# A change to a kernel

A Trainium2 kernel in raw Bass. Each change is traced through the code before it is run; then its result is given, and at the end why.

## The inputs

The reference program's inputs, by name, type and shape:

~~~text
r_price: float32 [2048]
r_x_cat: int32 [26, 2048]
L0_rec_emb_tables: float32 [26, 12500, 64]
L0_rec_Wp: float32 [1, 64]
L0_rec_bp: float32 [64]
L0_rec_W1: float32 [64, 128]
L0_rec_b1: float32 [128]
L0_rec_W2: float32 [128, 64]
L0_rec_b2: float32 [64]
L0_rec_Wt1: float32 [415, 256]
L0_rec_bt1: float32 [256]
L0_rec_Wt2: float32 [256, 1]
L0_rec_bt2: float32 [1]
~~~

## The kernel

This version passes the check below.

~~~python
from contextlib import ExitStack
import concourse.bass as bass
from concourse import mybir
FIELDS, VOCAB, BATCH, D = 26, 12500, 2048, 64
BM1, BM2, TM1 = 128, 64, 256
P = 128
TILES = BATCH // P
SLOTS = FIELDS + 1
PAD = 32
QUAD = 32
GROUP = P // QUAD
HALF = P // 2
UNITS = 2
UNIT = HALF // UNITS
GROUPS = HALF // GROUP
ROUNDS = 4
RG = GROUPS // ROUNDS
SLABS = -(-SLOTS // GROUP)
BANK = 512
CHUNKS = [(0, 8), (8, 16), (16, 24), (24, 26)]
WARM = {TILES - 2: (0, 12, 4, 1, 1), TILES - 1: (0, 7, 3, 1, 1)}
TO_GRAM, TO_TOP = 4, 5
NPAIR = SLOTS * (SLOTS - 1) // 2
ROW = FIELDS * D
WP, BP, B1, B2, BT1, WT2, BT2 = 0, 1, 2, 3, 4, 6, 8
CONSTS = 9
def rec_kernel(nc, price, x_cat, table, consts, w1, w2, wt1_pairs, wt1_dense, out):
    fp32, i32, u32 = mybir.dt.float32, mybir.dt.int32, mybir.dt.uint32
    ALU, ACT = mybir.AluOpType, mybir.ActivationFunctionType
    with ExitStack() as ctx:
        def sb(name, shape, dt=fp32):
            return ctx.enter_context(nc.sbuf_tensor(name, shape, dt))
        def pb(name, shape):
            return ctx.enter_context(nc.psum_tensor(name, shape, fp32))
        def sem(name):
            return ctx.enter_context(nc.semaphore(name))
        raw_idx = sb("raw_idx", [P, TILES * FIELDS], i32)
        field_base = sb("field_base", [P, FIELDS], i32)
        last_base = sb("last_base", [P, FIELDS], i32)
        wrap = sb("wrap", [P, TILES * FIELDS])
        wrapped = sb("wrapped", [P, TILES * FIELDS])
        clamped = sb("clamped", [P, TILES * FIELDS])
        row_idx = sb("row_idx", [P, TILES * FIELDS], u32)
        gathered = sb("gathered", [P, TILES * ROW])
        feats = sb("feats", [P, HALF, PAD])
        gram = sb("gram", [P, SLABS * P])
        ident = sb("ident", [P, P])
        price_bc = sb("price_bc", [P, BATCH])
        dense = sb("dense", [D, P])
        hidden = sb("hidden", [BM1, P])
        dense_out = sb("dense_out", [BM2, P])
        top = sb("top", [P, 2 * P])
        scores = sb("scores", [1, BATCH])
        consts_sb = sb("consts_sb", [P, CONSTS])
        w1_sb, w2_sb = sb("w1_sb", [D, BM1]), sb("w2_sb", [BM1, BM2])
        wt1p_sb, wt1d_sb = sb("wt1p_sb", [P, SLABS * TM1]), sb("wt1d_sb", [BM2, TM1])
        def const(col, part=slice(0, P)):
            return consts_sb[part, col:col + 1]
        ps_gram = [pb(f"ps_gram{i}", [P, 2 * BANK]) for i in range(2)]
        ps_trans = [pb(f"ps_trans{i}", [P, BANK]) for i in range(2)]
        ps_mlp = [pb(f"ps_mlp{i}", [P, BANK]) for i in range(2)]
        ps_top = [ps_mlp[m][:, 0:P] for m in range(2)]
        ps_hidden = ps_mlp[0][:, P:2 * P]
        ps_dense_out = ps_mlp[0][0:BM2, 2 * P:3 * P]
        ps_score = ps_mlp[1][0:1, P:2 * P]
        first_idx_loaded = sem("first_idx_loaded")
        idx_loaded = sem("idx_loaded")
        base_made = sem("base_made")
        idx_step = sem("idx_step")
        rows_made = sem("rows_made")
        small_loaded = sem("small_loaded")
        price_loaded = sem("price_loaded")
        pairs_loaded = sem("pairs_loaded")
        ident_zeroed = sem("ident_zeroed")
        ident_made = sem("ident_made")
        feats_zeroed = sem("feats_zeroed")
        chunk_gathered = [sem(f"chunk_gathered{c}") for c in range(len(CHUNKS))]
        chunk_transposed = [sem(f"chunk_transposed{c}") for c in range(len(CHUNKS))]
        trans_evac_dve = sem("trans_evac_dve")
        trans_evac_act = sem("trans_evac_act")
        dense_made = sem("dense_made")
        dense_slot_set = sem("dense_slot_set")
        hidden_summed = sem("hidden_summed")
        hidden_made = sem("hidden_made")
        dense_out_summed = sem("dense_out_summed")
        dense_out_made = sem("dense_out_made")
        gram_done = sem("gram_done")
        gram_evac_dve = sem("gram_evac_dve")
        gram_evac_act = sem("gram_evac_act")
        top_summed = [sem(f"top_summed{m}") for m in range(2)]
        top_made = sem("top_made")
        score_summed = sem("score_summed")
        score_stored = sem("score_stored")
        out_written = sem("out_written")
        rows = table.rearrange("f v d -> (f v) d")
        NC = len(CHUNKS)
        gram_to = gram[:, :].rearrange("p (j h g s) -> p h g j s", j=SLABS, h=2, g=GROUPS, s=GROUP)
        gram_from = [ps[:, :].rearrange("p (h g s j c) -> p h g s j c", h=2, g=RG, s=GROUP, j=PAD // GROUP, c=GROUP)
                     for ps in ps_gram]
        def evacuate_gram(copy, r, quads):
            last = None
            for s in quads:
                for c in range(GROUP):
                    last = copy(gram_to[QUAD * c:QUAD * (c + 1), :, RG * r:RG * (r + 1), :, s],
                                gram_from[r % 2][QUAD * s:QUAD * (s + 1), :, :, s, 0:SLABS, c])
            return last
        def evacuate_chunk(copy, c, q):
            f0, f1 = CHUNKS[c]
            n = (f1 - f0) // 2
            src = ps_trans[c % 2][:, 0:n * P].rearrange("p (k h b) -> p h b k", k=n, h=2)
            for h in range(2):
                last = copy(feats[D * h:D * (h + 1), :, 1 + f0 + q:f1 + q:2], src[D * q:D * (q + 1), h, :, :])
            return last
        def evacuate_unit_chunk(copy, c, kk):
            f0, f1 = CHUNKS[c]
            src = ps_trans[c % 2][:, :].rearrange("p (m q h b) -> p m q h b", m=BANK // P, q=2, h=2)
            for u in range(UNITS):
                slots = [s for s in range(f0 + kk, f1, 2) if s // (FIELDS // 2) == u]
                if not slots:
                    continue
                m0, n, f = (slots[0] - f0) // 2, len(slots), 1 + 2 * (slots[0] % (FIELDS // 2))
                for h in range(2):
                    dst = feats[D * h:D * (h + 1), UNIT * u:UNIT * (u + 1), f:f + 4 * n]
                    dst = dst.rearrange("p b (m r) -> p m r b", r=4)[:, :, 0:2, :]
                    last = copy(dst, src[D * kk:D * (kk + 1), m0:m0 + n, :, h, :])
            return last
        block = ctx.enter_context(nc.Block())
        @block.sync
        def _(sp):
            sp.dma_start(raw_idx[:, 0:FIELDS], x_cat[:, 0:FIELDS]).then_inc(first_idx_loaded, 16)
            sp.dma_start(raw_idx[:, FIELDS:], x_cat[:, FIELDS:]).then_inc(idx_loaded, 16)
            sp.dma_start(price_bc[:, :], price.rearrange("(o b) -> o b", o=1).to_broadcast([P, BATCH])).then_inc(price_loaded, 16)
            sp.dma_start(wt1p_sb[:, :], wt1_pairs).then_inc(pairs_loaded, 16)
            sp.wait_ge(score_stored, TILES + 1)
            sp.dma_start(out.rearrange("(o b) -> o b", o=1), scores[:, :]).then_inc(out_written, 16)
            sp.wait_ge(out_written, 16)
        @block.gpsimd
        def _(pool):
            pool.iota(field_base[:, :], pattern=[[VOCAB, FIELDS]], base=0, channel_multiplier=0).then_inc(base_made, 1)
            for q in range(2):
                pool.wait_ge(base_made, q + 1)
                pool.iota(last_base[HALF * q:HALF * (q + 1), :], pattern=[[0, UNITS], [2 * VOCAB, FIELDS // 2]],
                          base=q * VOCAB, channel_multiplier=0).then_inc(base_made, 1)
            pool.wait_ge(base_made, 3)
            pool.memset(ident[:, :], 0.0).then_inc(ident_zeroed, 1)
            pool.wait_ge(ident_zeroed, 1)
            pool.affine_select(out=ident[:, :], in_=ident[:, :], compare_op=ALU.not_equal, fill=1.0,
                               base=0, pattern=[[-1, P]], channel_multiplier=1).then_inc(ident_made, 1)
            for t in range(TILES):
                if t == 0:
                    pool.wait_ge(rows_made, 1)
                else:
                    pool.wait_ge(rows_made, 3)
                for c, (f0, f1) in enumerate(CHUNKS):
                    if t > 0:
                        pool.wait_ge(chunk_gathered[c], 16 * (f1 - f0) * t)
                    for f in range(f0, f1):
                        at = t * FIELDS + f
                        pool.indirect_dma_start(out=gathered[:, at * D:(at + 1) * D], out_offset=None, in_=rows,
                                                in_offset=bass.IndirectOffsetOnAxis(ap=row_idx[:, at:at + 1], axis=0))\
                            .then_inc(chunk_gathered[c], 16)
        @block.scalar
        def _(act):
            act.dma_start(consts_sb[:, :], consts).then_inc(small_loaded, 16)
            act.dma_start(w1_sb[:, :], w1).then_inc(small_loaded, 16)
            act.dma_start(w2_sb[:, :], w2).then_inc(small_loaded, 16)
            act.dma_start(wt1d_sb[:, :], wt1_dense).then_inc(small_loaded, 16)
            act.wait_ge(small_loaded, 16 * 4)
            act.wait_ge(price_loaded, 16)
            act.wait_ge(feats_zeroed, 1)
            act.sem_inc(trans_evac_act, 2)
            act.sem_inc(gram_evac_act, 2)
            act.sem_inc(score_stored, 1)
            def dense_features(dst, part, first, n, t):
                return nc.scalar.activation(dst, price_bc[part, t * P + first:t * P + first + n], ACT.Identity,
                                            bias=const(BP, part), scale=const(WP, part))
            def odd_fields(c, t, evacuate=evacuate_chunk):
                act.wait_ge(chunk_transposed[c], t + 1)
                evacuate(nc.scalar.copy, c, 1).then_inc(trans_evac_act, 1)
            def gram_round(r, t):
                act.wait_ge(gram_done, ROUNDS * t + r + 1)
                evacuate_gram(nc.scalar.copy, r, (2, 3)).then_inc(gram_evac_act, 1)
            def dense_parts(t):
                dense_features(dense[:, :], slice(0, D), 0, P, t).then_inc(dense_made, 1)
                dense_features(feats[0:D, :, 0], slice(0, D), 0, HALF, t).then_inc(dense_slot_set, 1)
                dense_features(feats[D:P, :, 0], slice(D, P), HALF, HALF, t).then_inc(dense_slot_set, 1)
            def hidden_relu(t):
                act.wait_ge(hidden_summed, t + 1)
                nc.scalar.activation(hidden[:, :], ps_hidden, ACT.Relu, bias=const(B1)).then_inc(hidden_made, 1)
            def dense_out_relu(t):
                act.wait_ge(dense_out_summed, t + 1)
                nc.scalar.activation(dense_out[:, :], ps_dense_out, ACT.Relu, bias=const(B2, slice(0, BM2)))\
                    .then_inc(dense_out_made, 1)
            def top_relu(t):
                act.wait_ge(top_summed[0], t + 1)
                nc.scalar.activation(top[:, 0:P], ps_top[0], ACT.Relu, bias=const(BT1)).then_inc(top_made, 1)
            def store_scores(t):
                act.wait_ge(score_summed, t + 1)
                nc.scalar.activation(scores[:, t * P:(t + 1) * P], ps_score, ACT.Identity,
                                     bias=const(BT2, slice(0, 1))).then_inc(score_stored, 1)
            def tile(t, first=False, next_evacuate=evacuate_chunk):
                dense_parts(t)
                odd_fields(1, t)
                hidden_relu(t)
                odd_fields(2, t)
                dense_out_relu(t)
                odd_fields(3, t)
                if not first:
                    store_scores(t - 1)
                for r in range(ROUNDS):
                    gram_round(r, t)
                odd_fields(0, t + 1, evacuate=next_evacuate)
                top_relu(t)
            odd_fields(0, 0)
            tile(0, first=True)
            for t in range(1, TILES - 2):
                tile(t)
            tile(TILES - 2, next_evacuate=evacuate_unit_chunk)
            t = TILES - 1
            dense_parts(t)
            odd_fields(1, t, evacuate_unit_chunk)
            hidden_relu(t)
            dense_out_relu(t)
            store_scores(t - 1)
            for r in range(ROUNDS // 2):
                gram_round(r, t)
            odd_fields(2, t, evacuate_unit_chunk)
            odd_fields(3, t, evacuate_unit_chunk)
            for r in range(ROUNDS // 2, ROUNDS):
                gram_round(r, t)
            top_relu(t)
            store_scores(t)
        @block.vector
        def _(dve):
            steps = [0]
            def step(instruction):
                instruction.then_inc(idx_step, 1)
                steps[0] += 1
                dve.wait_ge(idx_step, steps[0])
            def clamp(a, b):
                step(nc.vector.tensor_scalar(wrap[:, a:b], raw_idx[:, a:b], 0.0, float(VOCAB), ALU.is_lt, ALU.mult))
                step(nc.vector.tensor_tensor(wrapped[:, a:b], wrap[:, a:b], raw_idx[:, a:b], ALU.add))
                step(nc.vector.tensor_scalar(clamped[:, a:b], wrapped[:, a:b], 0.0, float(VOCAB - 1), ALU.max, ALU.min))
            dve.wait_ge(first_idx_loaded, 16)
            clamp(0, FIELDS)
            dve.wait_ge(base_made, 3)
            nc.vector.tensor_tensor(row_idx[:, 0:FIELDS], clamped[:, 0:FIELDS], field_base[:, :], ALU.add)\
                .then_inc(rows_made, 1)
            dve.wait_ge(idx_loaded, 16)
            clamp(FIELDS, TILES * FIELDS)
            a, b, e = FIELDS, (TILES - 1) * FIELDS, TILES * FIELDS
            nc.vector.tensor_tensor(row_idx[:, a:b].rearrange("p (t f) -> p t f", f=FIELDS),
                                    clamped[:, a:b].rearrange("p (t f) -> p t f", f=FIELDS),
                                    field_base[:, :].rearrange("p (o f) -> p o f", o=1)
                                    .to_broadcast([P, TILES - 2, FIELDS]), ALU.add).then_inc(rows_made, 1)
            nc.vector.tensor_tensor(row_idx[:, b:e], clamped[:, b:e], last_base[:, :], ALU.add)\
                .then_inc(rows_made, 1)
            nc.vector.memset(feats[:, :, :], 0.0).then_inc(feats_zeroed, 1)
            dve.wait_ge(feats_zeroed, 1)
            dve.wait_ge(small_loaded, 16 * 4)
            dve.sem_inc(trans_evac_dve, 2)
            dve.sem_inc(gram_evac_dve, 2)
            def even_fields(c, t, evacuate=evacuate_chunk):
                dve.wait_ge(chunk_transposed[c], t + 1)
                evacuate(nc.vector.tensor_copy, c, 0).then_inc(trans_evac_dve, 1)
            def gram_round(r, t):
                dve.wait_ge(gram_done, ROUNDS * t + r + 1)
                evacuate_gram(nc.vector.tensor_copy, r, (0, 1)).then_inc(gram_evac_dve, 1)
            def top_relu(t):
                dve.wait_ge(top_summed[1], t + 1)
                nc.vector.tensor_scalar(top[:, P:2 * P], ps_top[1], const(BT1 + 1), 0.0, ALU.add, ALU.max)\
                    .then_inc(top_made, 1)
            def tile(t, next_evacuate=evacuate_chunk):
                for c in range(1, NC):
                    even_fields(c, t)
                for r in range(ROUNDS):
                    gram_round(r, t)
                even_fields(0, t + 1, next_evacuate)
                top_relu(t)
            even_fields(0, 0)
            for t in range(TILES - 2):
                tile(t)
            tile(TILES - 2, evacuate_unit_chunk)
            t = TILES - 1
            even_fields(1, t, evacuate_unit_chunk)
            for r in range(ROUNDS // 2):
                gram_round(r, t)
            even_fields(2, t, evacuate_unit_chunk)
            even_fields(3, t, evacuate_unit_chunk)
            for r in range(ROUNDS // 2, ROUNDS):
                gram_round(r, t)
            top_relu(t)
        @block.tensor
        def _(pe):
            pe.wait_ge(ident_made, 1)
            pe.wait_ge(small_loaded, 16 * 4)
            pe.wait_ge(pairs_loaded, 16)
            def keep_warm(t, place, bank):
                if t in WARM and place > 0:
                    for _ in range(WARM[t][place - 1]):
                        nc.tensor.matmul(ps_trans[bank][:, 0:TM1], ident[:, :], wt1p_sb[:, 0:TM1], start=True, stop=True)
            def transpose_chunk(t, c):
                f0, f1 = CHUNKS[c]
                pe.wait_ge(trans_evac_dve, NC * t + c + 1)
                pe.wait_ge(trans_evac_act, NC * t + c + 1)
                keep_warm(t, c, c % 2)
                pe.wait_ge(chunk_gathered[c], 16 * (f1 - f0) * (t + 1))
                for k in range((f1 - f0) // 2):
                    f = f0 + 2 * k
                    last = nc.tensor.transpose(ps_trans[c % 2][:, k * P:(k + 1) * P],
                                               gathered[:, t * ROW + f * D:t * ROW + (f + 2) * D], ident[:, :])
                last.then_inc(chunk_transposed[c], 1)
            def hidden_layer(t):
                pe.wait_ge(dense_made, t + 1)
                nc.tensor.matmul(ps_hidden, w1_sb[:, :], dense[:, :], start=True, stop=True).then_inc(hidden_summed, 1)
            def dense_out_layer(t):
                pe.wait_ge(hidden_made, t + 1)
                nc.tensor.matmul(ps_dense_out, w2_sb[:, :], hidden[:, :], start=True, stop=True)\
                    .then_inc(dense_out_summed, 1)
            def gram_rounds(t, rounds, chunks):
                if chunks == NC and t in WARM:
                    pe.wait_ge(trans_evac_dve, NC * t + NC + 1)
                    pe.wait_ge(trans_evac_act, NC * t + NC + 1)
                    keep_warm(t, TO_GRAM, 0)
                pe.wait_ge(trans_evac_dve, NC * t + chunks + 2)
                pe.wait_ge(trans_evac_act, NC * t + chunks + 2)
                pe.wait_ge(dense_slot_set, 2 * t + 2)
                for r in rounds:
                    pe.wait_ge(gram_evac_dve, ROUNDS * t + r + 1)
                    pe.wait_ge(gram_evac_act, ROUNDS * t + r + 1)
                    for g in range(RG):
                        for h in range(2):
                            at = (RG * r + g) * GROUP
                            group = feats[D * h:D * (h + 1), at:at + GROUP, :].rearrange("p s j -> p (s j)")
                            last = nc.tensor.matmul(ps_gram[r % 2][:, h * BANK + g * P:h * BANK + (g + 1) * P],
                                                    group, group, start=True, stop=True)
                    last.then_inc(gram_done, 1)
            def top_layer(t):
                for m in range(2):
                    if m == 0:
                        pe.wait_ge(dense_out_made, t + 1)
                    else:
                        pe.wait_ge(score_stored, t + 1)
                    nc.tensor.matmul(ps_top[m], wt1d_sb[:, m * P:(m + 1) * P], dense_out[:, :], start=True, stop=False)
                    if m == 0:
                        keep_warm(t, TO_TOP, 1)
                        pe.wait_ge(gram_evac_dve, ROUNDS * t + ROUNDS + 2)
                        pe.wait_ge(gram_evac_act, ROUNDS * t + ROUNDS + 2)
                    for j in range(SLABS):
                        last = nc.tensor.matmul(ps_top[m], wt1p_sb[:, j * TM1 + m * P:j * TM1 + (m + 1) * P],
                                                gram[:, j * P:(j + 1) * P], start=False, stop=(j == SLABS - 1))
                    last.then_inc(top_summed[m], 1)
            def score(t):
                pe.wait_ge(top_made, 2 * t + 2)
                for m in range(2):
                    last = nc.tensor.matmul(ps_score, const(WT2 + m), top[:, m * P:(m + 1) * P],
                                            start=(m == 0), stop=(m == 1))
                last.then_inc(score_summed, 1)
            def tile(t, first=False):
                transpose_chunk(t, 1)
                if not first:
                    score(t - 1)
                hidden_layer(t)
                transpose_chunk(t, 2)
                dense_out_layer(t)
                transpose_chunk(t, 3)
                gram_rounds(t, range(ROUNDS), NC)
                transpose_chunk(t + 1, 0)
                top_layer(t)
            transpose_chunk(0, 0)
            tile(0, first=True)
            for t in range(1, TILES - 2):
                tile(t)
            tile(TILES - 2)
            t = TILES - 1
            transpose_chunk(t, 1)
            score(t - 1)
            hidden_layer(t)
            dense_out_layer(t)
            gram_rounds(t, range(ROUNDS // 2), 2)
            transpose_chunk(t, 2)
            transpose_chunk(t, 3)
            gram_rounds(t, range(ROUNDS // 2, ROUNDS), NC)
            top_layer(t)
            score(t)
def pair_places():
    slot = [f + 1 for f in range(FIELDS)] + [0]
    places = []
    for a in range(SLOTS):
        for b in range(a + 1, SLOTS):
            i, j = sorted((slot[a], slot[b]))
            places.append((QUAD * (j % GROUP) + i, j // GROUP))
    return places
def kernel(**inputs):
    import numpy as _np
    import concourse.bacc as _bacc
    from concourse import mybir as _mybir
    from concourse.bass_utils import run_bass_kernel_spmd as _run
    x = {k: _np.asarray(v) for k, v in inputs.items()}
    wt1 = x["L0_rec_Wt1"]
    at = _np.array(pair_places())
    pairs = _np.zeros((P, SLABS, TM1), wt1.dtype)
    pairs[at[:, 0], at[:, 1]] = wt1[:NPAIR]
    consts = _np.zeros((P, CONSTS), wt1.dtype)
    for half in (0, D):
        consts[half:half + D, WP] = x["L0_rec_Wp"][0]
        consts[half:half + D, BP] = x["L0_rec_bp"]
    consts[:BM1, B1] = x["L0_rec_b1"]
    consts[:BM2, B2] = x["L0_rec_b2"]
    consts[:, BT1:BT1 + 2] = x["L0_rec_bt1"].reshape(2, P).T
    consts[:, WT2:WT2 + 2] = x["L0_rec_Wt2"].reshape(2, P).T
    consts[0, BT2] = x["L0_rec_bt2"][0]
    cat = x["r_x_cat"].reshape(FIELDS, TILES, P)
    idx = cat.transpose(2, 1, 0).copy()
    idx[:, -1] = cat[:, -1].reshape(FIELDS // 2, 2, 2, UNITS, UNIT).transpose(1, 2, 4, 3, 0).reshape(P, FIELDS)
    idx = idx.reshape(P, TILES * FIELDS)
    laid = {
        "price": x["r_price"],
        "x_cat": idx,
        "table": x["L0_rec_emb_tables"],
        "consts": consts,
        "w1": x["L0_rec_W1"], "w2": x["L0_rec_W2"],
        "wt1_pairs": pairs.reshape(P, SLABS * TM1), "wt1_dense": wt1[NPAIR:],
    }
    nc = _bacc.Bacc("TRN2", target_bir_lowering=False, num_devices=1)
    arrays, args = {}, []
    for name, a in laid.items():
        a = _np.ascontiguousarray(a)
        arrays[f"in_{name}"] = a
        args.append(nc.dram_tensor(f"in_{name}", a.shape, _mybir.dt.from_np(a.dtype), kind="ExternalInput").ap())
    out = nc.dram_tensor("out_0", (BATCH,), _mybir.dt.float32, kind="ExternalOutput").ap()
    rec_kernel(nc, *args, out)
    r = _run(nc, [arrays], core_ids=[0])
    return r.results[0]["out_0"]
~~~

## The check

Each version is built for the chip and then run in the instruction-level simulator with its race detector on. The run must end, and the outputs must be finite and agree with the reference within bounds. A version can fail by a data race, a semaphore race, a deadlock, NaN or inf, wrong values, a read of memory that it has not written, or a refusal by the build. The simulator fills memory that was never written with NaN and refuses most reads of bytes that still belong to an earlier tile.

## Change 1, to the kernel above

~~~diff
--- before.py
+++ after.py
@@ -10,16 +10,20 @@
 QUAD = 32
 GROUP = P // QUAD
 HALF = P // 2
-UNITS = 2
-UNIT = HALF // UNITS
+UNITS = 4
+UNIT = P // UNITS
+SIDE = UNIT // 2
+COLS = FIELDS // UNITS
 GROUPS = HALF // GROUP
 ROUNDS = 4
 RG = GROUPS // ROUNDS
 SLABS = -(-SLOTS // GROUP)
 BANK = 512
 CHUNKS = [(0, 8), (8, 16), (16, 24), (24, 26)]
-WARM = {TILES - 2: (0, 12, 4, 1, 1), TILES - 1: (0, 7, 3, 1, 1)}
+WARM = {TILES - 2: (0, 12, 4, 1, 1), TILES - 1: (2, 6, 6, 1, 1)}
 TO_GRAM, TO_TOP = 4, 5
+UNIT_COLS = [[24 // UNITS * n + g for g in range(COLS)] + [24 + n // 2] * (n % 2 == 0) for n in range(UNITS)]
+EARLY = (UNITS - 1) * SIDE
 NPAIR = SLOTS * (SLOTS - 1) // 2
 ROW = FIELDS * D
 WP, BP, B1, B2, BT1, WT2, BT2 = 0, 1, 2, 3, 4, 6, 8
@@ -36,7 +40,6 @@
             return ctx.enter_context(nc.semaphore(name))
         raw_idx = sb("raw_idx", [P, TILES * FIELDS], i32)
         field_base = sb("field_base", [P, FIELDS], i32)
-        last_base = sb("last_base", [P, FIELDS], i32)
         wrap = sb("wrap", [P, TILES * FIELDS])
         wrapped = sb("wrapped", [P, TILES * FIELDS])
         clamped = sb("clamped", [P, TILES * FIELDS])
@@ -60,6 +63,10 @@
         ps_trans = [pb(f"ps_trans{i}", [P, BANK]) for i in range(2)]
         ps_mlp = [pb(f"ps_mlp{i}", [P, BANK]) for i in range(2)]
         ps_top = [ps_mlp[m][:, 0:P] for m in range(2)]
+        ps_top_parts = [ps_top[m].rearrange("p (h b) -> p h b", h=2) for m in range(2)]
+        top_parts = top[:, :].rearrange("p (m h b) -> p m h b", m=2, h=2)
+        gram_parts = gram[:, :].rearrange("p (j h b) -> p j h b", j=SLABS, h=2)
+        dense_out_parts = dense_out[:, :].rearrange("p (h b) -> p h b", h=2)
         ps_hidden = ps_mlp[0][:, P:2 * P]
         ps_dense_out = ps_mlp[0][0:BM2, 2 * P:3 * P]
         ps_score = ps_mlp[1][0:1, P:2 * P]
@@ -111,19 +118,25 @@
             for h in range(2):
                 last = copy(feats[D * h:D * (h + 1), :, 1 + f0 + q:f1 + q:2], src[D * q:D * (q + 1), h, :, :])
             return last
-        def evacuate_unit_chunk(copy, c, kk):
-            f0, f1 = CHUNKS[c]
-            src = ps_trans[c % 2][:, :].rearrange("p (m q h b) -> p m q h b", m=BANK // P, q=2, h=2)
-            for u in range(UNITS):
-                slots = [s for s in range(f0 + kk, f1, 2) if s // (FIELDS // 2) == u]
-                if not slots:
-                    continue
-                m0, n, f = (slots[0] - f0) // 2, len(slots), 1 + 2 * (slots[0] % (FIELDS // 2))
-                for h in range(2):
-                    dst = feats[D * h:D * (h + 1), UNIT * u:UNIT * (u + 1), f:f + 4 * n]
-                    dst = dst.rearrange("p b (m r) -> p m r b", r=4)[:, :, 0:2, :]
-                    last = copy(dst, src[D * kk:D * (kk + 1), m0:m0 + n, :, h, :])
+        def evacuate_unit(copy, n, kk):
+            src = ps_trans[n % 2][D * kk:D * (kk + 1), 0:COLS // 2 * P]
+            src = src.rearrange("p (m q h b) -> p h m q b", m=COLS // 2, q=UNITS, h=2)
+            for h in range(2):
+                dst = feats[D * h:D * (h + 1), SIDE * n:SIDE * (n + 1), 1:1 + 2 * UNITS * (COLS // 2)]
+                dst = dst.rearrange("p b (m k q) -> p k m q b", m=COLS // 2, k=2, q=UNITS)
+                last = copy(dst[:, kk], src[:, h])
             return last
+        def evacuate_shared(copy, n):
+            src = ps_trans[n % 2][0:D, COLS // 2 * P:(COLS // 2 + 1) * P]
+            src = src.rearrange("p (w e h b) -> p h w e b", w=2, e=2, h=2)
+            for h in range(2):
+                dst = feats[D * h:D * (h + 1), SIDE * n:SIDE * (n + 2), SLOTS - 2:SLOTS]
+                last = copy(dst.rearrange("p (w b) e -> p w e b", w=2), src[:, h])
+            return last
+        def top_part_of(m, n):
+            if n == 0:
+                return slice(0, EARLY), ps_top_parts[m][:, :, 0:EARLY]
+            return slice(EARLY, HALF), ps_trans[m][:, 0:UNIT].rearrange("p (h b) -> p h b", h=2)
         block = ctx.enter_context(nc.Block())
         @block.sync
         def _(sp):
@@ -137,20 +150,12 @@
         @block.gpsimd
         def _(pool):
             pool.iota(field_base[:, :], pattern=[[VOCAB, FIELDS]], base=0, channel_multiplier=0).then_inc(base_made, 1)
-            for q in range(2):
-                pool.wait_ge(base_made, q + 1)
-                pool.iota(last_base[HALF * q:HALF * (q + 1), :], pattern=[[0, UNITS], [2 * VOCAB, FIELDS // 2]],
-                          base=q * VOCAB, channel_multiplier=0).then_inc(base_made, 1)
-            pool.wait_ge(base_made, 3)
             pool.memset(ident[:, :], 0.0).then_inc(ident_zeroed, 1)
             pool.wait_ge(ident_zeroed, 1)
             pool.affine_select(out=ident[:, :], in_=ident[:, :], compare_op=ALU.not_equal, fill=1.0,
                                base=0, pattern=[[-1, P]], channel_multiplier=1).then_inc(ident_made, 1)
-            for t in range(TILES):
-                if t == 0:
-                    pool.wait_ge(rows_made, 1)
-                else:
-                    pool.wait_ge(rows_made, 3)
+            for t in range(TILES - 1):
+                pool.wait_ge(rows_made, 1 if t == 0 else 2)
                 for c, (f0, f1) in enumerate(CHUNKS):
                     if t > 0:
                         pool.wait_ge(chunk_gathered[c], 16 * (f1 - f0) * t)
@@ -159,6 +164,15 @@
                         pool.indirect_dma_start(out=gathered[:, at * D:(at + 1) * D], out_offset=None, in_=rows,
                                                 in_offset=bass.IndirectOffsetOnAxis(ap=row_idx[:, at:at + 1], axis=0))\
                             .then_inc(chunk_gathered[c], 16)
+            t = TILES - 1
+            pool.wait_ge(rows_made, 2 + 2 * UNITS)
+            for n in range(UNITS):
+                pool.wait_ge(chunk_gathered[n], 16 * (CHUNKS[n][1] - CHUNKS[n][0]) * t)
+                for col in UNIT_COLS[n]:
+                    at = t * FIELDS + col
+                    pool.indirect_dma_start(out=gathered[:, at * D:(at + 1) * D], out_offset=None, in_=rows,
+                                            in_offset=bass.IndirectOffsetOnAxis(ap=row_idx[:, at:at + 1], axis=0))\
+                        .then_inc(chunk_gathered[n], 16)
         @block.scalar
         def _(act):
             act.dma_start(consts_sb[:, :], consts).then_inc(small_loaded, 16)
@@ -177,6 +191,9 @@
             def odd_fields(c, t, evacuate=evacuate_chunk):
                 act.wait_ge(chunk_transposed[c], t + 1)
                 evacuate(nc.scalar.copy, c, 1).then_inc(trans_evac_act, 1)
+            def odd_unit(n, t):
+                act.wait_ge(chunk_transposed[n], t + 1)
+                evacuate_unit(nc.scalar.copy, n, 1).then_inc(trans_evac_act, 1)
             def gram_round(r, t):
                 act.wait_ge(gram_done, ROUNDS * t + r + 1)
                 evacuate_gram(nc.scalar.copy, r, (2, 3)).then_inc(gram_evac_act, 1)
@@ -191,6 +208,10 @@
                 act.wait_ge(dense_out_summed, t + 1)
                 nc.scalar.activation(dense_out[:, :], ps_dense_out, ACT.Relu, bias=const(B2, slice(0, BM2)))\
                     .then_inc(dense_out_made, 1)
+            def part_relu(t, n):
+                part, sums = top_part_of(0, n)
+                act.wait_ge(top_summed[0], t + 1 + n)
+                nc.scalar.activation(top_parts[:, 0, :, part], sums, ACT.Relu, bias=const(BT1)).then_inc(top_made, 1)
             def top_relu(t):
                 act.wait_ge(top_summed[0], t + 1)
                 nc.scalar.activation(top[:, 0:P], ps_top[0], ACT.Relu, bias=const(BT1)).then_inc(top_made, 1)
@@ -198,7 +219,7 @@
                 act.wait_ge(score_summed, t + 1)
                 nc.scalar.activation(scores[:, t * P:(t + 1) * P], ps_score, ACT.Identity,
                                      bias=const(BT2, slice(0, 1))).then_inc(score_stored, 1)
-            def tile(t, first=False, next_evacuate=evacuate_chunk):
+            def tile(t, first=False, next_fields=odd_fields):
                 dense_parts(t)
                 odd_fields(1, t)
                 hidden_relu(t)
@@ -209,26 +230,25 @@
                     store_scores(t - 1)
                 for r in range(ROUNDS):
                     gram_round(r, t)
-                odd_fields(0, t + 1, evacuate=next_evacuate)
+                next_fields(0, t + 1)
                 top_relu(t)
             odd_fields(0, 0)
             tile(0, first=True)
             for t in range(1, TILES - 2):
                 tile(t)
-            tile(TILES - 2, next_evacuate=evacuate_unit_chunk)
+            tile(TILES - 2, next_fields=odd_unit)
             t = TILES - 1
             dense_parts(t)
-            odd_fields(1, t, evacuate_unit_chunk)
             hidden_relu(t)
             dense_out_relu(t)
             store_scores(t - 1)
-            for r in range(ROUNDS // 2):
-                gram_round(r, t)
-            odd_fields(2, t, evacuate_unit_chunk)
-            odd_fields(3, t, evacuate_unit_chunk)
-            for r in range(ROUNDS // 2, ROUNDS):
-                gram_round(r, t)
-            top_relu(t)
+            gram_round(0, t)
+            for n in range(1, UNITS):
+                odd_unit(n, t)
+                if n == UNITS - 1:
+                    part_relu(t, 0)
+                gram_round(n, t)
+            part_relu(t, 1)
             store_scores(t)
         @block.vector
         def _(dve):
@@ -243,7 +263,7 @@
                 step(nc.vector.tensor_scalar(clamped[:, a:b], wrapped[:, a:b], 0.0, float(VOCAB - 1), ALU.max, ALU.min))
             dve.wait_ge(first_idx_loaded, 16)
             clamp(0, FIELDS)
-            dve.wait_ge(base_made, 3)
+            dve.wait_ge(base_made, 1)
             nc.vector.tensor_tensor(row_idx[:, 0:FIELDS], clamped[:, 0:FIELDS], field_base[:, :], ALU.add)\
                 .then_inc(rows_made, 1)
             dve.wait_ge(idx_loaded, 16)
@@ -253,8 +273,15 @@
                                     clamped[:, a:b].rearrange("p (t f) -> p t f", f=FIELDS),
                                     field_base[:, :].rearrange("p (o f) -> p o f", o=1)
                                     .to_broadcast([P, TILES - 2, FIELDS]), ALU.add).then_inc(rows_made, 1)
-            nc.vector.tensor_tensor(row_idx[:, b:e], clamped[:, b:e], last_base[:, :], ALU.add)\
-                .then_inc(rows_made, 1)
+            for q in range(UNITS):
+                part = slice(UNIT * q, UNIT * (q + 1))
+                base = field_base[part, 0:24].rearrange("p (o g q) -> p q o g", o=1, q=UNITS)[:, q]
+                nc.vector.tensor_tensor(row_idx[part, b:b + 24].rearrange("p (n g) -> p n g", n=UNITS),
+                                        clamped[part, b:b + 24].rearrange("p (n g) -> p n g", n=UNITS),
+                                        base.to_broadcast([UNIT, UNITS, COLS]), ALU.add).then_inc(rows_made, 1)
+                nc.vector.tensor_tensor(row_idx[part, b + 24:e], clamped[part, b + 24:e],
+                                        field_base[part, 24 + q % 2:25 + q % 2].to_broadcast([UNIT, 2]), ALU.add)\
+                    .then_inc(rows_made, 1)
             nc.vector.memset(feats[:, :, :], 0.0).then_inc(feats_zeroed, 1)
             dve.wait_ge(feats_zeroed, 1)
             dve.wait_ge(small_loaded, 16 * 4)
@@ -263,33 +290,41 @@
             def even_fields(c, t, evacuate=evacuate_chunk):
                 dve.wait_ge(chunk_transposed[c], t + 1)
                 evacuate(nc.vector.tensor_copy, c, 0).then_inc(trans_evac_dve, 1)
+            def even_unit(n, t):
+                dve.wait_ge(chunk_transposed[n], t + 1)
+                if n % 2 == 0:
+                    evacuate_shared(nc.vector.tensor_copy, n)
+                evacuate_unit(nc.vector.tensor_copy, n, 0).then_inc(trans_evac_dve, 1)
             def gram_round(r, t):
                 dve.wait_ge(gram_done, ROUNDS * t + r + 1)
                 evacuate_gram(nc.vector.tensor_copy, r, (0, 1)).then_inc(gram_evac_dve, 1)
+            def part_relu(t, n):
+                part, sums = top_part_of(1, n)
+                dve.wait_ge(top_summed[1], t + 1 + n)
+                nc.vector.tensor_scalar(top_parts[:, 1, :, part], sums, const(BT1 + 1), 0.0, ALU.add, ALU.max)\
+                    .then_inc(top_made, 1)
             def top_relu(t):
                 dve.wait_ge(top_summed[1], t + 1)
                 nc.vector.tensor_scalar(top[:, P:2 * P], ps_top[1], const(BT1 + 1), 0.0, ALU.add, ALU.max)\
                     .then_inc(top_made, 1)
-            def tile(t, next_evacuate=evacuate_chunk):
+            def tile(t, next_fields=even_fields):
                 for c in range(1, NC):
                     even_fields(c, t)
                 for r in range(ROUNDS):
                     gram_round(r, t)
-                even_fields(0, t + 1, next_evacuate)
+                next_fields(0, t + 1)
                 top_relu(t)
             even_fields(0, 0)
             for t in range(TILES - 2):
                 tile(t)
-            tile(TILES - 2, evacuate_unit_chunk)
+            tile(TILES - 2, next_fields=even_unit)
             t = TILES - 1
-            even_fields(1, t, evacuate_unit_chunk)
-            for r in range(ROUNDS // 2):
-                gram_round(r, t)
-            even_fields(2, t, evacuate_unit_chunk)
-            even_fields(3, t, evacuate_unit_chunk)
-            for r in range(ROUNDS // 2, ROUNDS):
-                gram_round(r, t)
-            top_relu(t)
+            gram_round(0, t)
+            for n in range(1, UNITS):
+                even_unit(n, t)
+                gram_round(n, t)
+            part_relu(t, 0)
+            part_relu(t, 1)
         @block.tensor
         def _(pe):
             pe.wait_ge(ident_made, 1)
@@ -310,6 +345,19 @@
                     last = nc.tensor.transpose(ps_trans[c % 2][:, k * P:(k + 1) * P],
                                                gathered[:, t * ROW + f * D:t * ROW + (f + 2) * D], ident[:, :])
                 last.then_inc(chunk_transposed[c], 1)
+            def transpose_unit(t, n):
+                pe.wait_ge(trans_evac_dve, NC * t + n + 1)
+                pe.wait_ge(trans_evac_act, NC * t + n + 1)
+                keep_warm(t, n, n % 2)
+                pe.wait_ge(chunk_gathered[n], 16 * ((CHUNKS[n][1] - CHUNKS[n][0]) * t + len(UNIT_COLS[n])))
+                for m in range(COLS // 2):
+                    at = (t * FIELDS + UNIT_COLS[n][2 * m]) * D
+                    last = nc.tensor.transpose(ps_trans[n % 2][:, m * P:(m + 1) * P], gathered[:, at:at + 2 * D], ident[:, :])
+                if n % 2 == 0:
+                    at = (t * FIELDS + UNIT_COLS[n][COLS]) * D
+                    last = nc.tensor.transpose(ps_trans[n % 2][0:D, COLS // 2 * P:(COLS // 2 + 1) * P],
+                                               gathered[:, at:at + D], ident[:, :])
+                last.then_inc(chunk_transposed[n], 1)
             def hidden_layer(t):
                 pe.wait_ge(dense_made, t + 1)
                 nc.tensor.matmul(ps_hidden, w1_sb[:, :], dense[:, :], start=True, stop=True).then_inc(hidden_summed, 1)
@@ -318,10 +366,11 @@
                 nc.tensor.matmul(ps_dense_out, w2_sb[:, :], hidden[:, :], start=True, stop=True)\
                     .then_inc(dense_out_summed, 1)
             def gram_rounds(t, rounds, chunks):
-                if chunks == NC and t in WARM:
-                    pe.wait_ge(trans_evac_dve, NC * t + NC + 1)
-                    pe.wait_ge(trans_evac_act, NC * t + NC + 1)
-                    keep_warm(t, TO_GRAM, 0)
+                if t in WARM:
+                    pe.wait_ge(trans_evac_dve, NC * t + chunks + 1)
+                    pe.wait_ge(trans_evac_act, NC * t + chunks + 1)
+                    if chunks == NC:
+                        keep_warm(t, TO_GRAM, 0)
                 pe.wait_ge(trans_evac_dve, NC * t + chunks + 2)
                 pe.wait_ge(trans_evac_act, NC * t + chunks + 2)
                 pe.wait_ge(dense_slot_set, 2 * t + 2)
@@ -350,13 +399,26 @@
                         last = nc.tensor.matmul(ps_top[m], wt1p_sb[:, j * TM1 + m * P:j * TM1 + (m + 1) * P],
                                                 gram[:, j * P:(j + 1) * P], start=False, stop=(j == SLABS - 1))
                     last.then_inc(top_summed[m], 1)
+            def top_part(t, m, n, rounds):
+                if m == 0:
+                    pe.wait_ge(dense_out_made, t + 1)
+                else:
+                    pe.wait_ge(score_stored, t + 1)
+                part, to = top_part_of(m, n)
+                nc.tensor.matmul(to, wt1d_sb[:, m * P:(m + 1) * P], dense_out_parts[:, :, part], start=True, stop=False)
+                pe.wait_ge(gram_evac_dve, ROUNDS * t + rounds + 2)
+                pe.wait_ge(gram_evac_act, ROUNDS * t + rounds + 2)
+                for j in range(SLABS):
+                    last = nc.tensor.matmul(to, wt1p_sb[:, j * TM1 + m * P:j * TM1 + (m + 1) * P], gram_parts[:, j, :, part],
+                                            start=False, stop=(j == SLABS - 1))
+                last.then_inc(top_summed[m], 1)
             def score(t):
-                pe.wait_ge(top_made, 2 * t + 2)
+                pe.wait_ge(top_made, 2 * t + (4 if t == TILES - 1 else 2))
                 for m in range(2):
                     last = nc.tensor.matmul(ps_score, const(WT2 + m), top[:, m * P:(m + 1) * P],
                                             start=(m == 0), stop=(m == 1))
                 last.then_inc(score_summed, 1)
-            def tile(t, first=False):
+            def tile(t, first=False, next_transpose=transpose_chunk):
                 transpose_chunk(t, 1)
                 if not first:
                     score(t - 1)
@@ -365,23 +427,26 @@
                 dense_out_layer(t)
                 transpose_chunk(t, 3)
                 gram_rounds(t, range(ROUNDS), NC)
-                transpose_chunk(t + 1, 0)
+                next_transpose(t + 1, 0)
                 top_layer(t)
             transpose_chunk(0, 0)
             tile(0, first=True)
             for t in range(1, TILES - 2):
                 tile(t)
-            tile(TILES - 2)
+            tile(TILES - 2, next_transpose=transpose_unit)
             t = TILES - 1
-            transpose_chunk(t, 1)
             score(t - 1)
             hidden_layer(t)
             dense_out_layer(t)
-            gram_rounds(t, range(ROUNDS // 2), 2)
-            transpose_chunk(t, 2)
-            transpose_chunk(t, 3)
-            gram_rounds(t, range(ROUNDS // 2, ROUNDS), NC)
-            top_layer(t)
+            gram_rounds(t, (0,), 1)
+            for n in range(1, UNITS):
+                if n == UNITS - 1:
+                    top_part(t, 0, 0, n)
+                transpose_unit(t, n)
+                gram_rounds(t, (n,), n + 1)
+            top_part(t, 1, 0, UNITS - 1)
+            for m in range(2):
+                top_part(t, m, 1, UNITS)
             score(t)
 def pair_places():
     slot = [f + 1 for f in range(FIELDS)] + [0]
@@ -412,7 +477,9 @@
     consts[0, BT2] = x["L0_rec_bt2"][0]
     cat = x["r_x_cat"].reshape(FIELDS, TILES, P)
     idx = cat.transpose(2, 1, 0).copy()
-    idx[:, -1] = cat[:, -1].reshape(FIELDS // 2, 2, 2, UNITS, UNIT).transpose(1, 2, 4, 3, 0).reshape(P, FIELDS)
+    last = cat[:, -1].reshape(FIELDS, 2, UNITS, SIDE)
+    idx[:, -1, 0:24] = last[0:24].reshape(COLS, UNITS, 2, UNITS, SIDE).transpose(1, 2, 4, 3, 0).reshape(P, 24)
+    idx[:, -1, 24:] = last[24:].reshape(2, 2, 2, 2, SIDE).transpose(3, 0, 1, 4, 2).reshape(P, 2)
     idx = idx.reshape(P, TILES * FIELDS)
     laid = {
         "price": x["r_price"],
~~~

### Trace

1. Hunks in order.
- Constants: UNITS 4, UNIT 32, SIDE 16, COLS 6, EARLY 48. `UNIT_COLS` is [0..5,24], [6..11], [12..17,25], [18..23]. `WARM[15]` is (2,6,6,1,1).
- `last_base` removed.
- New (h b) views of `ps_top`, `top`, `gram`, `dense_out`.
- `evacuate_unit`, `evacuate_shared`: `ps_trans[n%2]` to `feats`. `top_part_of`: `ps_mlp[m]` or `ps_trans[m][:, 0:32]`.
- Pool: two iotas and the `base_made` waits removed, `rows_made` waits changed, tile 15 gathers by unit.
- ACT: `odd_unit`, `part_relu`, new tail.
- DVE: `base_made` 1, eight `row_idx` writes, `even_unit`, `part_relu`, new tail.
- PE: `transpose_unit`, `gram_rounds` waits, `top_part`, `top_made` count, new tail.
- Host: new index layout for tile 15.

2. Removed Pool block. `base_made` now ends at 1 and its only waiter is `dve.wait_ge(base_made, 1)`. The dropped wait stood before the `ident` memset, which does not touch `field_base`; `ident_zeroed` still guards `affine_select`.

3. `rows_made`. DVE gives 1, then 2, then 2 per q, total 10. Pool waits 1, 2 and `2 + 2 * UNITS` = 10. Can 2 be met by a later increment? All come from one queue, and the Trainium skill, page "PSUM — Partial Sum Buffer", states that the VectorE and ScalarE queues are strict FIFO and that an increment attached to an engine instruction fires at its completion. Increment 2 belongs to the write of tiles 1 to 14. `clamped` is closed by the last `step`. Both SBUF inputs use `part`, so they start in the same quadrant. `base` has shape [32,1,6] and broadcasts to [32,4,6].

4. Index layout against the bases. Host: `reshape(g,q,h,n,b).transpose(1,2,4,3,0)` puts field 4g+q of sample 64h+16n+b at partition 32q+16h+b, column 6n+g. `"p (o g q) -> p q o g"` indexed at q gives base 4g+q, which agrees. Shared columns: dims (e,h,a,w,b) go to partition 64w+32e+16h+b, column 24+a, with unit n = 2a+w. Quadrant q = 2w+e, so `24 + q % 2` is field 24+e. All 26 columns are written on all four quadrants.

5. `chunk_gathered[n]`. After tile 14 the values are 1920, 1920, 1920, 480, and Pool waits for exactly these before issuing more. Tile 15 adds 7, 6, 7, 6 DMAs. PE waits 16·127, 16·126, 16·127, 16·36, each the final total, so no partial count meets them.

6. Transposes and evacuation. Transpose m covers columns 2m, 2m+1 of the unit, so partition half kk holds g = 2m+kk, with free order (q h b). The destination slot is 1+8m+4k+q = 1+4g+q, field plus one, for samples 16n..16n+15 of half h. The shared transpose writes `[0:D, 384:512]` and `evacuate_shared` reads that range as (w e h b) into slots 25+e, samples 16(n+w)+b. n = 0 and n = 2 cover samples 0 to 63. DVE reads partitions 0:64, ACT 64:128, which are different quadrants of the bank. In `even_unit` the shared copies come before the copy that increments.

7. Reuse of `ps_trans`. The counters start at 2 and chunk (t,c) raises them to 4t+c+3.
- `transpose_unit(15,0)` waits 61 = chunk (14,2), the last reader of bank 0.
- n=1 waits 62 = chunk (14,3), bank 1, before its 2 warm matmuls.
- n=2 waits 63 = unit 0. n=3 waits 64 = unit 1.
- `keep_warm(15, TO_GRAM, 0)` follows a wait for 65 = unit 2.
Every write into a bank follows both engines' reads of it.

8. `feats` and the gram rounds. RG = 4, so round r reads samples 16r..16r+15, unit r. `gram_rounds(15,(n,),n+1)` waits 63+n = unit n; slots 25, 26 of units 1 and 3 were copied with units 0 and 2. `dense_slot_set` 32 covers slot 0. Can an evacuation overwrite `feats` under a gram matmul? It waits `chunk_transposed[n]` 16, and that transpose is issued after the preceding round; the same page states that matmuls start and complete in program order. `gram` of tile 14 is read by `top_layer(14)`, which precedes `gram_done` 61 in that order. `ps_gram[r%2]` is guarded by the waits 61+r, round r−2.

9. Early top parts. `gram_to` places round r at columns 16r..16r+15 of each half, so 0:48 is rounds 0 to 2. Round r raises the counter to 63+r, and `top_part(.., rounds=3)` waits 65. `top_part(15,0,0,3)` writes `ps_mlp[0]` columns 0:48 and 64:112 after `dense_out_made` 16, which ACT gives after its last earlier read of that bank. `top_part(15,1,0,3)` waits `score_stored` 16 = 1 + 15 stores, and `score(14)` already waited `top_made` 30 for DVE's read of `ps_top[1]`. Round 3's evacuation may overlap it, writing columns 48:64 while PE reads 0:48; the elements are disjoint. Shapes: moving [64,2,48] and [128,2,48], output [128,2,48], one bank.

10. Late top parts. The first matmul is issued before the gram wait, so the bank must already be free. `ps_trans[0]` was last read by unit 2 (65) and `ps_trans[1]` by unit 3; `pe.wait_ge(trans_evac_dve, NC * t + chunks + 2)` and its ACT twin wait 66 in the last `gram_rounds`. The slab matmuls wait 66 on `gram_evac`, round 3. Each group runs its 8 matmuls with no other `start=True` in its bank between them, so the written-bits are cleared once and then accumulate.

11. Relus and score. `top_summed[m]` reaches 16 with part 0 and 17 with part 1; `part_relu` waits `t + 1 + n`. ACT reads `ps_mlp[0]` then `ps_trans[0]`, DVE `ps_mlp[1]` then `ps_trans[1]`, and PE writes none of them again until `score(15)`. That waits 34 = 30 + 4, the final total, which also covers DVE's read of `ps_mlp[1]`. `top` is filled by 0:48 and 48:64 in both halves. `score_stored` ends at 17 = TILES + 1.

12. Deadlock? PE hidden and dense_out match ACT's order, and `score(14)` waits only for `top_made` 30, from tile 14's relus. Round 0 needs unit 0 and `dense_parts(15)`, both earlier on their engines. For n = 1, 2 the chain is transpose, unit copies, gram round, gram copies. At n = 3 `top_part` needs round 2's copies, which depend only on `gram_done` 63. ACT's `part_relu(15,0)` needs `top_summed[0]` 16, given before transpose 3. DVE's part relus come after its round 3, which the late parts need and which waits only on `gram_done` 64. The chain has no cycle.

13. Weighing. Layouts, counts and bank reuse all close on printed lines. The riskiest new access is the early `start=True` matmul into `ps_trans[1][:, 0:32]`, closed by the waits for 66 on `trans_evac_dve` and `trans_evac_act`. What remains is the builder's handling of the strided three-dimensional matmul output and the 64-column transpose; on the first the Trainium skill speaks of speed and of which written-bits are set, not of a refusal. The version should pass.

Verdict before the run: it passes the check (chance of passing: 85 in 100).

### Result

The version passed the check. It also gave the right result on a Trainium2 chip.

## Why change 1 passed

A near version failed with a data race:

~~~text
PsumBankConflict: PSUM bank conflict (core 0): Activation READ(ps_trans0) and the earlier DVE READ(ps_trans0) both use PSUM bank 4, partitions 0-31, and nothing orders them: the earlier instruction is DVE instruction #634 and engine Activation is only synchronized with DVE instructions through #615.
Prior Instruction I-3134 : DVE TensorCopy out=[dt.float32@feats_set+25:[[2048, 64], [512, 2], [1, 2], [32, 16]]] in=[dt.float32@ps_trans0_set+384:[[512, 64], [32, 4], [1, 16]]]  update:S[trans_evac_dve]++1
[cut]
~~~

From that version to this one (the hunks that bear on the fault; 5 others are left out):

~~~diff
--- before.py
+++ after.py
@@ -126,11 +126,16 @@
                 dst = dst.rearrange("p b (m k q) -> p k m q b", m=COLS // 2, k=2, q=UNITS)
                 last = copy(dst[:, kk], src[:, h])
-            if n % 2 == 0:
-                src = ps_trans[n % 2][0:D, COLS // 2 * P:(COLS // 2 + 1) * P]
-                src = src.rearrange("p (w e h b) -> p h w e b", w=2, e=2, h=2)
-                dst = feats[D * kk:D * (kk + 1), SIDE * n:SIDE * (n + 2), SLOTS - 2:SLOTS]
-                dst = dst.rearrange("p (w b) e -> p w e b", w=2)
-                last = copy(dst, src[:, kk])
             return last
+        def evacuate_shared(copy, n):
+            src = ps_trans[n % 2][0:D, COLS // 2 * P:(COLS // 2 + 1) * P]
+            src = src.rearrange("p (w e h b) -> p h w e b", w=2, e=2, h=2)
+            for h in range(2):
+                dst = feats[D * h:D * (h + 1), SIDE * n:SIDE * (n + 2), SLOTS - 2:SLOTS]
+                last = copy(dst.rearrange("p (w b) e -> p w e b", w=2), src[:, h])
+            return last
+        def top_part_of(m, n):
+            if n == 0:
+                return slice(0, EARLY), ps_top_parts[m][:, :, 0:EARLY]
+            return slice(EARLY, HALF), ps_trans[m][:, 0:UNIT].rearrange("p (h b) -> p h b", h=2)
         block = ctx.enter_context(nc.Block())
         @block.sync
@@ -288,12 +293,15 @@
             def even_unit(n, t):
                 dve.wait_ge(chunk_transposed[n], t + 1)
+                if n % 2 == 0:
+                    evacuate_shared(nc.vector.tensor_copy, n)
                 evacuate_unit(nc.vector.tensor_copy, n, 0).then_inc(trans_evac_dve, 1)
             def gram_round(r, t):
                 dve.wait_ge(gram_done, ROUNDS * t + r + 1)
                 evacuate_gram(nc.vector.tensor_copy, r, (0, 1)).then_inc(gram_evac_dve, 1)
-            def part_relu(t, part, n):
+            def part_relu(t, n):
+                part, sums = top_part_of(1, n)
                 dve.wait_ge(top_summed[1], t + 1 + n)
-                nc.vector.tensor_scalar(top_parts[:, 1, :, part], ps_top_parts[1][:, :, part], const(BT1 + 1), 0.0,
-                                        ALU.add, ALU.max).then_inc(top_made, 1)
+                nc.vector.tensor_scalar(top_parts[:, 1, :, part], sums, const(BT1 + 1), 0.0, ALU.add, ALU.max)\
+                    .then_inc(top_made, 1)
             def top_relu(t):
                 dve.wait_ge(top_summed[1], t + 1)
~~~

The easiest place to break is the shared transpose, which lands in `ps_trans[n % 2][0:D, COLS // 2 * P:(COLS // 2 + 1) * P]`: partitions 0:64, columns 384:512. `even_unit` and `odd_unit` both start on `chunk_transposed[n]`, and nothing orders them against each other.

The Trainium skill, page "PSUM — Partial Sum Buffer", states the rule: two engines on one bank and 32-partition quadrant at once collide, read against read included, while different quadrants of a bank are safe. The message agrees.

`evacuate_unit` keeps the engines apart with `[D * kk:D * (kk + 1), ...]`, DVE on 0:64 and ACT on 64:128, as `evacuate_chunk` does with `D * q`. The shared block is read only through `evacuate_shared(nc.vector.tensor_copy, n)` in `even_unit`, so ACT stays off partitions 0:64 of that bank during these copies.

The near version had the shared copy inside `evacuate_unit` as `copy(dst, src[:, kk])`, with source partitions `0:D` for both engines. The message's DVE copy I-3134 reads `ps_trans0_set+384` over 64 partitions and writes `feats_set+25`: the shared copy of unit 0, kk = 0. The Activation instruction is cut from the message; it is likely the kk = 1 twin, on the same partitions. The near version on a chip: not run.

The trace in hindsight. Step 6 decided it: "DVE reads partitions 0:64, ACT 64:128", with the shared copies placed in `even_unit`. It gave this one line and did not state the collision rule; step 13 named the `start=True` matmul into `ps_trans[1]` as the riskiest access, while the near version failed on the shared read. The counts hold on recount: 10, 127/126/127/36, 61 to 66, 34, 17. The two doubts of step 13, the strided matmul output and the 64-column transpose, are settled: the build accepted both, and the chip run gave the right result. No step rested on left-out lines.

To carry over. When VectorE and ScalarE evacuate one PSUM bank after the same semaphore and a change adds a block that fills only some partitions, list the source partitions of every copy per engine. No 32-partition quadrant of the bank may be read by both unless a wait orders them.
